# A change to a kernel

A Trainium2 kernel in Tile for eight cores. Each change is traced through the code before it is run; then its result is given, and at the end why.

## The inputs

From the reference program:

~~~python
kernel_name = 'mk_adaln_d2_jaxref_r4_a226e6'
~~~

The reference program's inputs, by name, type and shape, before any split over the cores:

~~~text
L0_attn_x: bfloat16 [8, 1024, 256]
L0_attn_W_query: bfloat16 [256, 256]
L0_attn_W_key: bfloat16 [256, 256]
L0_attn_W_value: bfloat16 [256, 256]
L0_attn_W_proj: bfloat16 [256, 256]
L0_attn_b_proj: bfloat16 [256]
L0_ffn_W_r: bfloat16 [256, 256]
L0_ffn_W_k: bfloat16 [256, 256]
L0_ffn_W_v: bfloat16 [256, 256]
L0_ffn_mu_r: bfloat16 [256]
L0_ffn_mu_k: bfloat16 [256]
L0_c: bfloat16 [8, 256]
L0_wmod: bfloat16 [256, 1536]
L1_attn_Wq: bfloat16 [256, 256]
L1_attn_Wk: bfloat16 [256, 256]
L1_attn_Wv: bfloat16 [256, 256]
L1_attn_Wo: bfloat16 [256, 256]
L1_ffn_W: bfloat16 [256, 256]
L1_ffn_b: bfloat16 [256]
L1_ffn_lora_down: bfloat16 [4, 100]
L1_ffn_lora_up: bfloat16 [50, 4]
L1_ffn_down_aux: bfloat16 [100, 256]
L1_ffn_up_aux: bfloat16 [256, 50]
L1_c: bfloat16 [8, 256]
L1_wmod: bfloat16 [256, 1536]
~~~

## The kernel

This version passes the check below.

~~~python
import contextlib
import numpy as np
import ml_dtypes
import concourse.bass as bass
from concourse import mybir
F32 = mybir.dt.float32
BF16 = mybir.dt.bfloat16
ALU = mybir.AluOpType
ACTF = mybir.ActivationFunctionType
ET = mybir.EngineType
CORES = ("core_a", "core_b", "hbm")
T = 1024
D = 256
CH = 256
NCH = T // CH
LAG = 2
WARM = (12, 2, 2, 1)
SUM_MIN, SUM_MAX = 1e-25, 1e25
def input_shard_spec():
    return {
        "L0_attn_x": (CORES, None, None),
        "L0_c": (CORES, None),
        "L1_c": (CORES, None),
    }
def _bf(a):
    return np.asarray(a, np.float32).astype(ml_dtypes.bfloat16)
def _constants():
    p = np.arange(128)
    sub = p % 32
    loc = np.arange(CH)
    hi, lo = (loc // 32) * 32, loc % 32
    pos_q = np.zeros((128, CH), np.float32)
    pos_k = np.zeros((128, CH), np.float32)
    for a, v in ((20, -hi), (21, -lo), (22, -hi), (23, -lo)):
        pos_q[sub == a] = v
    for a, v in ((16, hi), (17, lo), (18, hi), (19, lo)):
        pos_k[sub == a] = v
    pos_k[(sub == 24) | (sub == 25)] = 1.0
    slopes = (2.0 ** (-8.0 * np.arange(1, 17, dtype=np.float32) / 16)).astype(np.float32)
    s_hi = _bf(slopes).astype(np.float32)
    s_lo = _bf(slopes - s_hi).astype(np.float32)
    add = np.zeros((128, 2, 4, NCH), np.float32)
    for oe in range(4):
        o, e = divmod(oe, 2)
        for r in range(4):
            h = 8 * o + 2 * r + e
            for c in range(NCH):
                b = 32 * r
                add[b + 16 : b + 18, 0, oe, c] = s_hi[h]
                add[b + 18 : b + 20, 0, oe, c] = s_lo[h]
                add[[b + 20, b + 22], 0, oe, c] = -CH * c
                add[[b + 16, b + 18], 1, oe, c] = CH * c
                add[b + 20 : b + 22, 1, oe, c] = s_hi[h]
                add[b + 22 : b + 24, 1, oe, c] = s_lo[h]
    cf = np.zeros((128, 56), np.float32)
    cf[:, 48] = (sub == 24) | (sub == 25)
    cf[:, 49] = 1.0
    cf[16 * np.arange(8), 40 + np.arange(8)] = 1.0
    cf[:, 0:32] = add.reshape(128, 32)
    cf[:, 32] = (sub < 16)
    cf[:, 33] = (sub >= 16)
    cf[:, 34:38] = -0.5
    cb = np.zeros((128, 128 + 128 + 2 * CH + 64 + 128), np.float32)
    cb[:, 0:128] = np.eye(128)
    cb[0, 128:256] = 1.0
    cb[32, 128:256] = 1.0
    cb[:, 256 : 256 + CH] = pos_q
    cb[:, 256 + CH : 256 + 2 * CH] = pos_k
    cb[:, 256 + 2 * CH : 256 + 2 * CH + 16] = 1.0
    cb[:, 256 + 2 * CH + 48 : 256 + 2 * CH + 64] = 1.0
    cb[:, -128:] = np.where(np.arange(128)[None, :] > np.arange(128)[:, None], -1e30, 0.0)
    inv = 1.0 / 10000.0 ** (np.arange(0, 16, 2, dtype=np.float32) / 16)
    ang = np.arange(T, dtype=np.float32)[None, :] * inv[p % 8][:, None].astype(np.float32)
    trig = np.stack([np.cos(ang), np.sin(ang)], axis=1)
    return cf.astype(np.float32), _bf(cb), _bf(trig)
def _units(l):
    per = CH // 128
    units = [(c, 0, per) for c in range(NCH)]
    return units if l == 0 else units[:-1] + [(NCH - 1, b, 1) for b in range(per)]
def _bins(unit):
    c, b0, nb = unit
    bins, cur, used = [], [], 0
    first = c * (CH // 128) + b0
    for kb in list(range(first, first + nb)) + list(range(first)):
        q0 = max(0, 128 * (kb - first))
        w = 128 * nb - q0
        if used + w > 512:
            bins.append((cur, used))
            cur, used = [], 0
        cur.append((kb, used, q0, w, kb >= first))
        used += w
    bins.append((cur, used))
    return bins
class _Fillers:
    def __init__(self):
        self.items, self.done, self.ready, self.credit, self.now = [], set(), set(), 0.0, 0
    def add(self, label, g, pieces, deadline, after=(), attention=None, free=False, at=0):
        it = dict(key=(deadline, len(self.items)), label=label, g=g, left=pieces, after=after, attention=attention, at=at, free=free)
        self.items.append(it)
        self.items.sort(key=lambda x: x["key"])
    def runnable(self, free):
        return [
            it for it in self.items
            if it["free"] == free and it["at"] <= self.now and all(a in self.done for a in it["after"])
            and (it["attention"] is None or it["attention"] in self.ready)
        ]
    def advance(self, it):
        free = it["free"]
        try:
            n = next(it["g"]) or 0
        except StopIteration:
            self.items.remove(it)
            self.done.add(it["label"])
            return False
        it["at"], it["free"] = self.now + abs(n), n < 0
        if not free:
            it["left"] -= 1
        return not free
    def slot(self, now, second):
        self.now = now
        if not second:
            rate, sofar = 0.0, 0
            for it in self.items:
                sofar += max(it["left"], 1)
                rate = max(rate, sofar / max(it["key"][0] - now, 1))
            self.credit = min(self.credit + rate, 3.0)
        while any([self.advance(it) or True for it in self.runnable(True)]):
            pass
        if self.credit >= 1.0 and self.pump():
            self.credit -= 1.0
            return True
        return False
    def pump(self, limit=None):
        while True:
            for it in self.runnable(True):
                self.advance(it)
            run = [it for it in self.runnable(False) if limit is None or it["key"] <= limit]
            if not run:
                return False
            if self.advance(run[0]):
                return True
    def flush(self, label):
        now = self.now
        while any(it["label"] == label or label is None for it in self.items):
            if not self.pump(next((it["key"] for it in self.items if it["label"] == label), None)):
                self.now += 0.5
        self.now = now
class _Kernel:
    def __init__(self, tc, ins, out, tables, safe):
        self.tc, self.nc, self.ins, self.out, self.tables, self.safe = tc, tc.nc, ins, out, tables, safe
    def misc(self, shape, dt=F32):
        if not self.startup and not self.spare:
            return self.ps_misc.tile(shape, dt, name="misc")
        t = self.ps_s.tile([128, 2, 512], F32, name="st")[:, 0, :]
        t = t if dt == F32 else t.bitcast(dt)
        if len(shape) == 3:
            t = t[:, 0 : shape[1] * shape[2]].rearrange("p (a b) -> p a b", a=shape[1])
        elif len(shape) == 4:
            t = t[:, 0 : shape[1] * shape[2] * shape[3]].rearrange("p (a b c) -> p a b c", a=shape[1], b=shape[2])
        return t
    def load_consts(self):
        nc, sb, ins = self.nc, self.const, self.ins
        cf, cb, trig = self.tables
        self.x_in = []
        x = ins["L0_attn_x"]
        for c in range(NCH):
            t = sb.tile([128, CH // 128, D], BF16, name=f"xin{c}")
            self.x_in.append(t)
        xv = x[0, :, :].rearrange("(c b p) d -> c p b d", p=128, b=CH // 128)
        nc.sync.dma_start(out=self.x_in[0][:], in_=xv[0])
        self.cf = sb.tile([128, 56], F32, name="cf")
        nc.sync.dma_start(out=self.cf[:], in_=cf[:, :])
        self.cb = sb.tile([128, cb.shape[1]], BF16, name="cb")
        self.cvec = []
        for l in range(2):
            t = sb.tile([128, 2], BF16, name=f"cvec{l}")
            nc.scalar.dma_start(out=t[:], in_=ins[f"L{l}_c"][0, :].rearrange("(k p) -> p k", p=128))
            self.cvec.append(t)
            if l == 0:
                nc.scalar.dma_start(out=self.cb[:], in_=cb[:, :])
                nc.scalar.activation(self.primed[:], self.zeros[:, 0:2], ACTF.Tanh)
        self.wmod = []
        for l in range(2):
            self.wmod.append(sb.tile([128, 2, 6 * D], BF16, name=f"wmod{l}"))
        wv = [ins[f"L{l}_wmod"][:, :].rearrange("(k p) n -> p k n", p=128) for l in range(2)]
        nc.sync.dma_start(out=self.wmod[0][:, :, 0:512], in_=wv[0][:, :, 0:512])
        self.ident = self.cb[:, 0:128]
        self.sel = self.cb[:, 128:256]
        self.pos = [self.cb[:, 256 : 256 + CH], self.cb[:, 256 + CH : 256 + 2 * CH]]
        self.ones = [self.cb[:, 256 + 2 * CH + 32 * e : 256 + 2 * CH + 32 * e + 32] for e in range(2)]
        self.w = {}
        def load(eng, name, k=2):
            t = sb.tile([128, k, D], BF16, name="w_" + name)
            eng.dma_start(out=t[:], in_=ins[name][:, :].rearrange("(k p) n -> p k n", p=128))
            self.w[name] = t
        load(nc.sync, "L0_attn_W_query")
        load(nc.scalar, "L0_attn_W_key")
        nc.sync.dma_start(out=self.x_in[1][:], in_=xv[1])
        load(nc.scalar, "L0_attn_W_value")
        nc.scalar.dma_start(out=self.x_in[2][:], in_=xv[2])
        nc.sync.dma_start(out=self.x_in[3][:], in_=xv[3])
        nc.sync.dma_start(out=self.wmod[0][:, :, 512:], in_=wv[0][:, :, 512:])
        load(nc.sync, "L0_attn_W_proj")
        for n in ("L0_ffn_W_r", "L0_ffn_W_k", "L0_ffn_W_v"):
            load(nc.sync, n)
        self.mu = sb.tile([128, 2, 2], BF16, name="mu")
        for i, n in enumerate(("L0_ffn_mu_r", "L0_ffn_mu_k")):
            nc.sync.dma_start(out=self.mu[:, i, :], in_=ins[n][:].rearrange("(k p) -> p k", p=128))
        self.bias_in = sb.tile([1, 2, D], BF16, name="bias_in")
        nc.sync.dma_start(out=self.bias_in[0:1, 0, :], in_=ins["L0_attn_b_proj"][:].rearrange("(o n) -> o n", o=1))
        nc.sync.dma_start(out=self.bias_in[0:1, 1, :], in_=ins["L1_ffn_b"][:].rearrange("(o n) -> o n", o=1))
        nc.sync.dma_start(out=self.wmod[1][:], in_=wv[1])
        for n in ("L1_attn_Wq", "L1_attn_Wk", "L1_attn_Wv", "L1_attn_Wo", "L1_ffn_W"):
            load(nc.sync, n)
        self.trig = sb.tile([128, 2, T], BF16, name="trig")
        nc.sync.dma_start(out=self.trig[:], in_=trig[:, :, :])
        self.ldnT = sb.tile([100, 4], BF16, name="ldnT")
        nc.sync.dma_start(out=self.ldnT[:], in_=ins["L1_ffn_lora_down"][:, :].rearrange("r k -> k r"))
        self.lup = sb.tile([50, 4], BF16, name="lup")
        nc.sync.dma_start(out=self.lup[:], in_=ins["L1_ffn_lora_up"][:, :])
        self.dna = sb.tile([100, D], BF16, name="dna")
        nc.sync.dma_start(out=self.dna[:], in_=ins["L1_ffn_down_aux"][:, :])
        self.upa = sb.tile([128, 2, 50], BF16, name="upa")
        nc.sync.dma_start(out=self.upa[:], in_=ins["L1_ffn_up_aux"][:, :].rearrange("(k p) n -> p k n", p=128))
        self.V = [[sb.tile([128, CH // 128, 384], BF16, name=f"V{l}{c}") for c in range(NCH)] for l in range(2)]
        self.wpad = [sb.tile([128, 2, 4, 4, 32], BF16, name=f"wpad{i}") for i in range(2)]
        nc.vector.memset(self.wpad[0][:], 0.0)
        nc.vector.memset(self.wpad[1][:], 0.0)
        self.brow = [sb.tile([128, D], BF16, name=f"brow{l}") for l in range(2)]
        self.headselb = sb.tile([128, 8], BF16, name="headselb")
        if not self.safe:
            self.good = sb.tile([128, 2 * CH // 128 * 8], F32, name="good")
        self.pad_values(0, 0)
        self.half = self.cf[:, 34:38]
        self.maxrow = self.cf[:, 48:49]
        self.maskb = self.cb[:, cb.shape[1] - 128 :]
    def pad_values(self, l, c):
        self.nc.gpsimd.memset(self.V[l][c][:].rearrange("p b (m x) -> p (b m) x", x=48)[:, :, 16:32], 0.0)
    def late_consts(self):
        nc = self.nc
        for c in range(1, NCH):
            self.pad_values(0, c)
        for l in range(2):
            nc.gpsimd.memset(self.brow[l][:], 0.0)
        nc.gpsimd.tensor_copy(self.headselb[:], self.cf[:, 40:48])
        if not self.safe:
            nc.gpsimd.memset(self.good[:], 1.0)
        for c in range(NCH):
            self.pad_values(1, c)
    def silu(self, l):
        nc, sb = self.nc, self.const
        th = sb.tile([128, 2], F32, name=f"mth{l}")
        nc.scalar.activation(th[:], self.cvec[l][:], ACTF.Tanh, scale=0.5)
        sf = sb.tile([128, 2], F32, name=f"sf_{l}")
        nc.vector.scalar_tensor_tensor(sf[:], th[:], 1.0, self.cvec[l][:], ALU.add, ALU.mult)
        s2 = sb.tile([128, 2], BF16, name=f"s2_{l}")
        nc.vector.tensor_copy(s2[:], sf[:])
        self.s2f[l] = sf
        self.s2[l] = s2
        self.modc[l] = sb.tile([128, 8], F32, name=f"modc{l}")
    def modulation(self, l, part):
        nc, sb = self.nc, self.const
        s2, wm = self.s2[l], self.wmod[l]
        ps = self.misc([128, 2, CH])
        todo = [x for j, x in enumerate(((0, 0), (1, 2), (3, 4), (4, 6))) if (j >= 2) == (part == 1)]
        for src, dst in todo:
            for k in range(2):
                for kk in range(2):
                    nc.tensor.matmul(
                        ps[:, 0, dst + k : dst + k + 1], wm[:, kk, src * D + k * 128 : src * D + k * 128 + 128],
                        s2[:, kk : kk + 1], start=kk == 0, stop=kk == 1,
                    )
        for src, dst in todo:
            one = 1.0 if src in (1, 4) else 0.0
            nc.vector.tensor_scalar(self.modc[l][:, dst : dst + 2], ps[:, 0, dst : dst + 2], 0.5, one, ALU.mult, ALU.add)
        if part == 0:
            return
        yield
        s2b = self.wk.tile([128, 3, 2, 128], BF16, name="s2b", bufs=1)
        rest = self.s2f[l]
        for i in range(3):
            nc.gpsimd.tensor_copy(s2b[:, i], rest[:].unsqueeze(2).to_broadcast([128, 2, 128]))
            if i < 2:
                nxt = sb.tile([128, 2], F32, name=f"s2r{l}{i}")
                nc.gpsimd.tensor_tensor(nxt[:], rest[:], s2b[:, i, :, 0], ALU.subtract)
                rest = nxt
        ps = self.misc([128, 2, D])
        for g, src in enumerate((2, 5)):
            for i in range(3):
                for kk in range(2):
                    nc.tensor.matmul(ps[:, g, :], s2b[:, i, kk, :], wm[:, kk, src * D : src * D + D], start=i + kk == 0, stop=i + kk == 3)
        a = self.wk.tile([128, 2, D], F32, name="gate_a", bufs=1)
        s = self.wk.tile([128, 2, D], F32, name="gate_s", bufs=1)
        self.gate[l] = sb.tile([128, 2, D], F32, name=f"gate{l}")
        nc.vector.tensor_scalar(s[:], ps[:], 0.0, 2.0, ALU.is_ge, ALU.mult)
        nc.vector.scalar_tensor_tensor(a[:], s[:], -1.0, ps[:], ALU.add, ALU.mult)
        nc.vector.tensor_scalar(a[:], a[:], 0.5, 0.25, ALU.mult, ALU.max)
        nc.vector.scalar_tensor_tensor(self.gate[l][:], s[:], -1.0, a[:], ALU.add, ALU.mult)
        g = self.gate[l][0:1, l, :]
        t = self.wk.tile([1, D], F32, name="brow_t", bufs=1)
        nc.gpsimd.tensor_tensor(t[:], self.bias_in[0:1, l, :], g, ALU.mult)
        nc.gpsimd.tensor_copy(self.brow[l][0:1, :], t[:])
        nc.gpsimd.tensor_tensor(self.brow[l][32:33, :], t[:], self.brow[l][0:1, :], ALU.subtract)
    def mu_columns(self):
        nc, sb = self.nc, self.const
        self.omu = sb.tile([128, 2, 2], F32, name="omu")
        self.muf = sb.tile([128, 2, 2], F32, name="muf")
        nc.vector.tensor_scalar(self.omu[:], self.mu[:], -1.0, 1.0, ALU.mult, ALU.add)
        nc.vector.tensor_copy(self.muf[:], self.mu[:])
    def prep_wpad(self, i):
        n = ("L0_attn_W_query", "L0_attn_W_key")[i]
        for e in range(2):
            src = self.w[n][:].rearrange("p k (o r e d) -> p (k o) r e d", o=2, r=4, e=2, d=16)[:, :, :, e, :]
            dst = self.wpad[i][:].rearrange("p k (o e) r x -> p (k o) e r x", o=2, e=2)[:, :, e, :, 0:16]
            self.nc.vector.tensor_copy(dst, src)
    def transposed(self, name):
        ps = self.misc([128, 2, D], BF16)
        w = self.w[name]
        for k in range(2):
            for o in range(2):
                self.nc.tensor.transpose(ps[:, k, o * 128 : o * 128 + 128], w[:, o, k * 128 : k * 128 + 128], self.ident)
        return ps
    def prep_ffn0(self):
        nc, sb = self.nc, self.const
        wp = sb.tile([128, 2, D], BF16, name="wproj0")
        nc.gpsimd.tensor_tensor(wp[:], self.w["L0_attn_W_proj"][:], self.gate[0][:, 0:1, :].to_broadcast([128, 2, D]), ALU.mult)
        self.wproj[0] = wp
        yield
        muf, omu = self.muf, self.omu
        self.wshift = []
        for i, n in enumerate(("L0_ffn_W_r", "L0_ffn_W_k")):
            ps = self.transposed(n)
            wt = sb.tile([128, 2, 2, D], BF16, name=f"wshift{i}")
            tw = self.wk.tile([128, 2, D], BF16, name="tw", bufs=1)
            nc.vector.tensor_copy(tw[:], ps[:])
            for k in range(2):
                nc.vector.tensor_scalar(wt[:, 0, k, :], tw[:, k, :], muf[:, i, k : k + 1], None, ALU.mult)
                nc.vector.tensor_scalar(wt[:, 1, k, :], tw[:, k, :], omu[:, i, k : k + 1], None, ALU.mult)
            self.wshift.append(wt)
            yield
        ps = self.transposed("L0_ffn_W_v")
        wt = sb.tile([128, 2, D], BF16, name="wvT")
        g = self.gate[0][:, 1:2, :].to_broadcast([128, 2, D])
        nc.vector.scalar_tensor_tensor(wt[:], ps[:], 0.5, g, ALU.mult, ALU.mult)
        self.wvT = wt
        yield
    def prep_l1(self):
        nc, sb = self.nc, self.const
        self.w1 = {}
        for n in ("L1_attn_Wq", "L1_attn_Wk"):
            ps = self.transposed(n)
            wt = sb.tile([128, 2, D], BF16, name="t_" + n)
            wr = sb.tile([128, 2, D], BF16, name="r_" + n)
            nc.vector.tensor_copy(wt[:], ps[:])
            pv = wt[:].rearrange("p k (h s d) -> p (k h) s d", s=2, d=8)
            rv = wr[:].rearrange("p k (h s d) -> p (k h) s d", s=2, d=8)
            nc.vector.tensor_scalar(rv[:, :, 0, :], pv[:, :, 1, :], -1.0, None, ALU.mult)
            nc.vector.tensor_copy(rv[:, :, 1, :], pv[:, :, 0, :])
            self.w1[n] = (wt, wr)
            if self.safe:
                pads = []
                for j, t in enumerate((wt, wr)):
                    p = sb.tile([128, 2, 4, 4, 32], BF16, name=f"pad_{n}{j}")
                    nc.gpsimd.memset(p[:], 0.0)
                    for e in range(2):
                        src = t[:].rearrange("p k (o r e d) -> p (k o) r e d", o=2, r=4, e=2, d=16)[:, :, :, e, :]
                        nc.vector.tensor_copy(p[:].rearrange("p k (o e) r x -> p (k o) e r x", o=2, e=2)[:, :, e, :, 0:16], src)
                    pads.append(p)
                self.w1[n] = pads
            yield
        ps = self.transposed("L1_attn_Wv")
        wt = sb.tile([128, 2, D], BF16, name="t_wv1")
        nc.vector.tensor_copy(wt[:], ps[:])
        self.w1["v"] = wt
        yield
        yield from self.modulation(1, 0) or ()
        yield
        yield from self.modulation(1, 1)
        yield 1.5
        ps = self.transposed("L1_attn_Wo")
        wt = sb.tile([128, 2, D], BF16, name="t_wo1")
        nc.vector.tensor_tensor(wt[:], ps[:], self.gate[1][:, 0:1, :].to_broadcast([128, 2, D]), ALU.mult)
        self.wproj[1] = wt
        yield
        ps = self.misc([128, 512])
        nc.tensor.matmul(ps[0:4, 0:D], self.ldnT[:], self.dna[:], start=True, stop=True)
        a = sb.tile([4, D], BF16, name="lora_a")
        nc.vector.tensor_copy(a[:], ps[0:4, 0:D])
        yield
        ps = self.misc([128, 1024], BF16)
        for k in range(2):
            nc.tensor.transpose(ps[0:50, k * 128 : k * 128 + 128], self.upa[:, k, :], self.ident)
        upT = sb.tile([50, D], BF16, name="upT")
        nc.vector.tensor_copy(upT[:], ps[0:50, 0:D])
        yield 1
        ps = self.misc([128, 512])
        nc.tensor.matmul(ps[0:4, 0:D], self.lup[:], upT[:], start=True, stop=True)
        bt = sb.tile([4, D], BF16, name="lora_b")
        nc.vector.tensor_copy(bt[:], ps[0:4, 0:D])
        yield
        ps = self.misc([128, 2, D])
        w = self.w["L1_ffn_W"]
        for k in range(2):
            nc.tensor.matmul(ps[:, k, :], a[:, k * 128 : k * 128 + 128], bt[:], start=k == 0, stop=False, skip_group_check=True)
        for k in range(2):
            for o in range(2):
                nc.tensor.matmul(
                    ps[:, k, o * 128 : o * 128 + 128], w[:, o, k * 128 : k * 128 + 128], self.ident,
                    start=False, stop=True, skip_group_check=True,
                )
        wt = sb.tile([128, 2, D], BF16, name="wtot")
        nc.vector.tensor_tensor(wt[:], ps[:], self.gate[1][:, 1:2, :].to_broadcast([128, 2, D]), ALU.mult)
        self.wtot = wt
        yield
    def layernorm(self, xt, mod, l, dst, off):
        nc, wk = self.nc, self.wk
        nb = xt.shape[1]
        st = wk.tile([128, nb, 6], F32, name="bnst")
        mv = wk.tile([128, nb, 2], F32, name="bnmv")
        for b in range(nb):
            nc.vector.bn_stats(st[:, b, :], xt[:, b, :])
            nc.vector.bn_aggr(mv[:, b, :], st[:, b, :])
        ve = wk.tile([128, nb], F32, name="ve")
        nc.vector.tensor_scalar(ve[:], mv[:, :, 1], 1e-5, None, ALU.add)
        rs = wk.tile([128, nb], F32, name="rs")
        nc.gpsimd.tensor_tensor(rs[:], ve[:], self.half[:, 0:nb], ALU.pow)
        yield -1
        xh = wk.tile([128, nb, D], BF16, name="xh")
        for b in range(nb):
            nc.vector.tensor_scalar(xh[:, b, :], xt[:, b, :], mv[:, b, 0:1], rs[:, b : b + 1], ALU.subtract, ALU.mult)
        yield 2
        ps = self.misc([128, 2, CH], BF16)
        for k in range(2):
            for b in range(nb):
                nc.tensor.transpose(ps[:, k, b * 128 : b * 128 + 128], xh[:, b, k * 128 : k * 128 + 128], self.ident)
        mc = self.modc[l]
        for k in range(2):
            nc.vector.tensor_scalar(
                dst[:, k, off : off + 128 * nb], ps[:, k, 0 : 128 * nb], mc[:, 4 * mod + 2 + k : 4 * mod + 3 + k],
                mc[:, 4 * mod + k : 4 * mod + 1 + k], ALU.mult, ALU.add,
            )
        yield 1
    def stage_a(self, l, c):
        nc = self.nc
        hT = self.wk.tile([128, 2, CH], BF16, name="hT")
        yield from self.layernorm(self.xres[l][c], 0, l, hT, 0)
        if l == 0:
            for o in range(2):
                for i in range(2):
                    ps = self.misc([128, 2, CH])
                    for e in range(2):
                        for k in range(2):
                            nc.tensor.matmul(ps[:, e, :], self.wpad[i][:, k, 2 * o + e].rearrange("p r x -> p (r x)"), hT[:, k, :], start=k == 0, stop=k == 1)
                    for e in range(2):
                        t = self.const.tile([128, CH], BF16, name=f"qk0_{i}{o}{e}{c}")
                        col = (i * 4 + 2 * o + e) * NCH + c
                        nc.vector.scalar_tensor_tensor(t[:], ps[:, e, :], self.cf[:, col : col + 1], self.pos[i], ALU.add, ALU.add)
                        self.qk[0][i][(c, o, e)] = t
                    yield
                if o == 0:
                    self.values_of(l, c, hT)
                    yield
            return
        else:
            cs = self.trig[:, 0, c * CH : c * CH + CH]
            sn = self.trig[:, 1, c * CH : c * CH + CH]
            for i, n in enumerate(("L1_attn_Wq", "L1_attn_Wk")):
                wt, wr = self.w1[n]
                for oe in range(4 if self.safe else 0):
                    o, e = divmod(oe, 2)
                    ps = self.misc([128, 2, CH])
                    for j, ww in enumerate((wt, wr)):
                        for k in range(2):
                            nc.tensor.matmul(ps[:, j, :], ww[:, k, oe].rearrange("p r x -> p (r x)"), hT[:, k, :], start=k == 0, stop=k == 1)
                    t1 = self.wk.tile([128, CH], BF16, name="rope1")
                    t2 = self.wk.tile([128, CH], BF16, name="rope2")
                    nc.vector.tensor_tensor(t1[:], ps[:, 0, :], cs, ALU.mult)
                    nc.vector.tensor_tensor(t2[:], ps[:, 1, :], sn, ALU.mult)
                    t = self.const.tile([128, CH], BF16, name=f"{'kq'[1 - i]}1_{o}{e}{c}")
                    nc.vector.tensor_tensor(t[:], t1[:], t2[:], ALU.add)
                    if i == 1:
                        nc.vector.tensor_scalar(t[:], t[:], self.maxrow, None, ALU.add)
                    self.qk[1][i][(c, o, e)] = t
                    yield
                for o in range(0 if self.safe else 2):
                    ps = self.misc([128, 2, CH])
                    for j, ww in enumerate((wt, wr)):
                        for k in range(2):
                            nc.tensor.matmul(ps[:, j, :], ww[:, k, o * 128 : o * 128 + 128], hT[:, k, :], start=k == 0, stop=k == 1)
                    t12 = self.wk.tile([128, 2, CH], BF16, name="rope")
                    nc.vector.tensor_tensor(t12[:], ps[:], self.trig[:, :, c * CH : c * CH + CH], ALU.mult)
                    t1, t2 = t12[:, 0, :], t12[:, 1, :]
                    if i == 1:
                        t = self.const.tile([128, CH], BF16, name=f"k1_{o}{c}")
                        nc.vector.tensor_tensor(t[:], t1, t2, ALU.add)
                        self.qk[1][1][(c, o, 0)] = self.qk[1][1][(c, o, 1)] = t
                    else:
                        t3 = self.wk.tile([128, CH], BF16, name="rope3")
                        nc.vector.tensor_tensor(t3[:], t1, t2, ALU.add)
                        for e in range(2):
                            t = self.const.tile([128, CH], BF16, name=f"q1_{o}{e}{c}")
                            nc.vector.tensor_scalar(t[:], t3[:], self.cf[:, 32 + e : 33 + e], None, ALU.mult)
                            self.qk[1][0][(c, o, e)] = t
                    yield
        self.values_of(l, c, hT)
        yield
    def values_of(self, l, c, hT):
        nc = self.nc
        wv = self.w["L0_attn_W_value"] if l == 0 else self.w1["v"]
        nb = CH // 128
        ps = self.misc([128, nb, D])
        for b in range(nb):
            for k in range(2):
                nc.tensor.matmul(ps[:, b, :], hT[:, k, b * 128 : b * 128 + 128], wv[:, k, :], start=k == 0, stop=k == 1)
        dst = self.V[l][c][:].rearrange("p b (m e d) -> p (b m) e d", e=3, d=16)
        src = ps[:].rearrange("p b (m e d) -> p (b m) e d", e=2, d=16)
        nc.vector.tensor_copy(dst[:, :, 0:3:2, :], src)
    def steps(self, l, unit):
        bins = _bins(unit)
        out = []
        for o in range(2):
            group = {}
            for e in range(2):
                for bi, (pieces, used) in enumerate(bins):
                    first = e == 0 and bi == 0
                    last = e == 1 and bi == len(bins) - 1
                    out.append((l, unit, o, e, pieces, used, first, last, group))
        return out
    def scores(self, step):
        nc = self.nc
        l, (c, b0, nb), o, e, pieces, used, first, last, group = step
        per = CH // 128
        qt = self.qk[l][0][(c, o, e)][:, 128 * b0 : 128 * (b0 + nb)]
        pts = []
        step_halves = ((0, 1), (2, 3)) if self.tight else ((0, 1, 2, 3),)
        for rows in step_halves:
            sts = {r // 2: self.ps_s.tile([128, 2, 512], F32, name="st") for r in rows[::2]}
            for kb, off, q0, w, diag in pieces:
                kt = self.qk[l][1][(kb // per, o, e)]
                kc = (kb % per) * 128
                for r in rows:
                    nc.tensor.matmul(
                        sts[r // 2][:, r % 2, off : off + w], kt[32 * r : 32 * r + 32, kc : kc + 128],
                        qt[32 * r : 32 * r + 32, q0 : q0 + w], start=True, stop=True,
                    )
            for st in sts.values():
                pt = self.ppool.tile([128, 2, 512], BF16, name="pt")
                nc.scalar.activation(pt[:, :, 0:used], st[:, :, 0:used], ACTF.Exp, scale=0.25)
                pts.append(pt)
            yield pts
    def mask(self, step, pts):
        for pt in pts:
            for kb, off, q0, w, diag in step[4]:
                if diag:
                    self.nc.gpsimd.affine_select(
                        pt[:, :, off : off + 128], pt[:, :, off : off + 128], pattern=[[0, 2], [1, 128]],
                        compare_op=ALU.is_ge, fill=0.0, base=0, channel_multiplier=-1,
                    )
    def keep_warm(self, n):
        acc = self.open_acc
        if acc is None:
            acc = self.ps_acc.tile([128, 2, CH], F32, name="acc")
        for _ in range(n):
            self.nc.tensor.matmul(
                acc[:].rearrange("p e q -> p (e q)"), self.zeros[:, 0:128], self.zeros[:], start=self.open_acc is None, stop=True, skip_group_check=True
            )
    def values(self, step, pts):
        nc = self.nc
        l, unit, o, e, pieces, used, first, last, group = step
        per = CH // 128
        if first:
            group["acc"] = self.ps_acc.tile([128, 2, CH], F32, name="acc")
        acc = group["acc"]
        for i, (kb, off, q0, w, diag) in enumerate(pieces):
            for which in range(2):
                for r in range(4):
                    v0 = 48 * (4 * o + r) + 16 * e
                    lhs = self.V[l][kb // per][:, kb % per, v0 : v0 + 32] if which == 0 else self.ones[e]
                    nc.tensor.matmul(
                        acc[32 * r : 32 * r + 32, which, q0 : q0 + w], lhs, pts[r // 2][:, r % 2, off : off + w],
                        start=first and i + which == 0, stop=True, skip_group_check=True,
                        tile_position=(0, 32 * r),
                    )
        self.open_acc = None if last else acc
        if last:
            ac = self.wk.tile([128, 2, CH], BF16, name="acs", bufs=6)
            w = 128 * unit[2]
            nc.vector.tensor_copy(ac[:, :, 0:w], acc[:, :, 0:w])
            self.acs[(l, unit, o)] = ac
    def normalise(self, l, unit, os):
        nc, wk = self.nc, self.wk
        nb, no = unit[2], len(os)
        ps = self.misc([128, no, nb, 8])
        for i, o in enumerate(os):
            for b in range(nb):
                nc.tensor.matmul(ps[:, i, b, :], self.acs[(l, unit, o)][:, 1, b * 128 : b * 128 + 128], self.headselb[:], start=True, stop=True)
        rc = wk.tile([128, no, nb, 8], BF16, name="rc")
        with nc.allow_low_precision("softmax reciprocals in bf16"):
            nc.vector.reciprocal(rc[:], ps[:])
        if not self.safe:
            sums, good = ps[:].rearrange("p o b h -> p (o b h)"), self.good[:, 0 : no * nb * 8]
            nc.vector.scalar_tensor_tensor(good, sums, SUM_MIN, good, ALU.is_ge, ALU.mult)
            nc.vector.scalar_tensor_tensor(good, sums, SUM_MAX, good, ALU.is_le, ALU.mult)
        rx = wk.tile([128, no, nb, 128], BF16, name="rx")
        nc.gpsimd.tensor_copy(
            rx[:].rearrange("p o b (h d) -> p (o b h) d", d=16), rc[:].rearrange("p o b h -> p (o b h)").unsqueeze(2).to_broadcast([128, 8 * no * nb, 16])
        )
        last = (l, unit) == (1, self.units[-1]) and 1 in os
        if last:
            self.keep_warm(4)
        yield 1.5
        if last and not self.safe:
            self.exchange_good()
        ps = self.misc([128, no, nb * 128])
        for i in range(no):
            for b in range(nb):
                nc.tensor.matmul(
                    ps[:, i, b * 128 : b * 128 + 128], rx[:, i, b, :], self.ident,
                    start=True, stop=True,
                )
        cx = wk.tile([128, 2, CH], BF16, name="ctx", bufs=3)
        for i, o in enumerate(os):
            nc.vector.tensor_tensor(cx[:, o, 0 : nb * 128], self.acs[(l, unit, o)][:, 0, 0 : nb * 128], ps[:, i, :], ALU.mult)
            self.ctxn[(l, unit, o)] = cx
        yield 1
    def rowmax(self, l, c):
        nc, wk = self.nc, self.wk
        per = CH // 128
        for o in range(2):
            for e in range(2):
                qt = self.qk[l][0][(c, o, e)]
                mt = wk.tile([128, per, 128], BF16, name="mt")
                nc.gpsimd.memset(mt[:], 0.0)
                for b in range(per):
                    for r in range(4):
                        rows = slice(32 * r, 32 * r + 32)
                        st = self.ps_s.tile([128, 2, 512], F32, name="st")
                        flat = st[:].rearrange("p a b -> p (a b)")
                        total = 0
                        for ck in range(c + 1):
                            w = CH if ck < c else 128 * (b + 1)
                            kt = self.qk[l][1][(ck, o, e)]
                            nc.tensor.matmul(
                                flat[:, total : total + w], qt[rows, 128 * b : 128 * b + 128], kt[rows, 0:w],
                                start=True, stop=ck < c, skip_group_check=True,
                            )
                            total += w
                        nc.tensor.matmul(flat[:, total - 128 : total], self.ident, self.maskb, start=False, stop=True, skip_group_check=True)
                        m = wk.tile([128, 1], F32, name="rm")
                        nc.vector.tensor_reduce(m[:], flat[:, 0:total], mybir.AxisListType.X, ALU.max)
                        hi, lo = (mt[:, b, 32 * r + i : 32 * r + i + 1] for i in (24, 25))
                        nc.vector.tensor_scalar(hi, m[:], -1.0, None, ALU.mult)
                        nc.vector.scalar_tensor_tensor(lo, m[:], -1.0, hi, ALU.mult, ALU.subtract)
                ps = self.misc([128, 2, CH], BF16)
                for b in range(per):
                    nc.tensor.transpose(ps[:, 0, 128 * b : 128 * b + 128], mt[:, b, :], self.ident)
                nc.vector.tensor_tensor(qt[:], ps[:, 0, :], qt[:], ALU.add)
    def exchange_good(self):
        nc, wk, cc = self.nc, self.wk, self.cc
        g = wk.tile([128, 1], F32, name="good1")
        nc.vector.tensor_reduce(g[:], self.good[:], mybir.AxisListType.X, ALU.min)
        ps = self.misc([128, 2, CH])
        nc.tensor.matmul(ps[:, 0, 0:1], self.cf[:, 49:50].to_broadcast([128, 128]), g[:], start=True, stop=True)
        mine = wk.tile([128, 8], F32, name="good2")
        nc.vector.tensor_copy(mine[:], ps[:, 0, 0:1].to_broadcast([128, 8]))
        inc = cc.remote_dma_broadcast_einops(self.goods[:], mine[:], remote_sem=cc.sems[len(self.units)], repeat="R p f -> S p R f")
        cc.wait_inc(cc.sems[len(self.units)], inc, acquire=[self.goods[:]])
        worst = wk.tile([128, 1], F32, name="good3")
        nc.vector.tensor_reduce(worst[:], self.goods[:], mybir.AxisListType.XY, ALU.min)
        nc.vector.tensor_scalar(self.bad[:], worst[:], 127.5, None, ALU.is_lt)
    def stage_c(self, l, unit, os=(0, 1)):
        nc, wk = self.nc, self.wk
        c, b0, nb = unit
        yield from self.normalise(l, unit, os)
        ps = self.misc([128, nb, D])
        for b in range(nb):
            for o in range(2):
                nc.tensor.matmul(ps[:, b, :], self.ctxn[(l, unit, o)][:, o, b * 128 : b * 128 + 128], self.wproj[l][:, o, :], start=o == 0, stop=o == 1 and l == 1)
            if l == 0:
                nc.tensor.matmul(ps[:, b, :], self.sel, self.brow[0][:], start=False, stop=True)
        if (l, unit) == (1, self.units[-1]):
            self.keep_warm(8)
        x1 = wk.tile([128, nb, D], F32, name="x1")
        nc.vector.tensor_tensor(x1[:], ps[:], self.xres[l][c][:, b0 : b0 + nb, :], ALU.add)
        if l == 0:
            h2 = wk.tile([128, 2, CH + 4], BF16, name="h2", bufs=3)
            yield from self.layernorm(x1, 1, 0, h2, 2)
            if c == 0:
                nc.gpsimd.memset(h2[:, :, 1:2], 0.0)
            else:
                nc.gpsimd.tensor_copy(h2[:, :, 1:2], self.h2prev[:, :, CH + 1 : CH + 2])
            self.h2prev = h2
            self.marks.add(f"h{c}")
            ps = self.misc([128, 2, CH])
            for m in range(2):
                i = 0
                for s in range(2):
                    for k in range(2):
                        nc.tensor.matmul(ps[:, m, :], self.wshift[1][:, s, k, m * 128 : m * 128 + 128], h2[:, k, 2 - s : 2 - s + CH], start=i == 0, stop=i == 3)
                        i += 1
            kr = wk.tile([128, 2, CH], BF16, name="kr")
            nc.vector.tensor_scalar(kr[:], ps[:], 0.0, None, ALU.max)
            k2 = wk.tile([128, 2, CH], BF16, name="k2")
            nc.gpsimd.tensor_tensor(k2[:], kr[:], kr[:], ALU.mult)
            yield
            ps = self.misc([128, nb, D])
            for b in range(nb):
                i = 0
                for s in range(2):
                    for k in range(2):
                        nc.tensor.matmul(ps[:, b, :], h2[:, k, 2 - s + b * 128 : 2 - s + b * 128 + 128], self.wshift[0][:, s, k, :], start=i == 0, stop=i == 3)
                        i += 1
            th = wk.tile([128, nb, D], F32, name="th")
            nc.scalar.activation(th[:], ps[:], ACTF.Tanh, scale=0.5)
            yield
            ps = self.misc([128, nb, D])
            for b in range(nb):
                for k in range(2):
                    nc.tensor.matmul(ps[:, b, :], k2[:, k, b * 128 : b * 128 + 128], self.wvT[:, k, :], start=k == 0, stop=k == 1)
            t = wk.tile([128, nb, D], F32, name="ffo")
            nc.vector.scalar_tensor_tensor(t[:], th[:], 1.0, ps[:], ALU.add, ALU.mult)
            x2 = self.const.tile([128, nb, D], F32, name=f"xres1_{c}")
            nc.gpsimd.tensor_tensor(x2[:], t[:], x1[:], ALU.add)
            self.xres[1].append(x2)
            yield -1
        else:
            h2 = wk.tile([128, 2, CH], BF16, name="h2b")
            yield from self.layernorm(x1, 1, 1, h2, 0)
            ps = self.misc([128, nb, D])
            for b in range(nb):
                for k in range(2):
                    nc.tensor.matmul(ps[:, b, :], h2[:, k, b * 128 : b * 128 + 128], self.wtot[:, k, :], start=k == 0, stop=False)
                nc.tensor.matmul(ps[:, b, :], self.sel, self.brow[1][:], start=False, stop=True)
            outb = self.outb[unit]
            nc.vector.tensor_tensor(outb[:], ps[:], x1[:], ALU.add)
            if not self.safe:
                self.send(unit)
            yield
    def send(self, unit):
        nc, cc, every = self.nc, self.cc, self.every[unit]
        sem = cc.sems[self.units.index(unit)]
        c, b0, nb = unit
        inc = cc.remote_dma_broadcast_einops(
            every[:].rearrange("p r b d -> p r (b d)"), self.outb[unit][:].rearrange("p b d -> p (b d)"),
            remote_sem=sem, repeat="R p f -> S p R f",
        )
        cc.wait_inc(sem, inc, acquire=[every[:]])
        t0 = c * CH + 128 * b0
        dst = self.out[:, t0 : t0 + 128 * nb, :].rearrange("r (b p) d -> p r b d", p=128)
        for b in range(nb):
            nc.sync.dma_start(out=dst[:, :, b, :], in_=every[:, :, b, :])
    def run(self, bad=None):
        self.bad, self.units = bad, _units(1)
        if not self.safe:
            return self.compute()
        with self.tc.tile_pool(name="outs", bufs=1) as pool:
            self.outb = {u: pool.tile([128, u[2], D], BF16, name=f"outb{u[0]}{u[1]}") for u in self.units}
            self.compute()
            with self.tc.tile_pool(name="land", bufs=1) as land:
                self.every = {u: land.tile([128, 8, u[2], D], BF16, name=f"every{u[0]}{u[1]}") for u in self.units}
                shared = [t[:] for t in self.every.values()]
                with self.tc.collective(replica_groups=[list(range(8))], shared_outs=shared, sems=len(shared)) as self.cc:
                    for u in self.units:
                        self.send(u)
    def compute(self):
        tc, nc = self.tc, self.nc
        self.s2f, self.s2, self.modc, self.gate, self.wproj = {}, {}, {}, {}, {}
        self.qk = [[{}, {}], [{}, {}]]
        self.open_acc = None
        self.startup, self.spare, self.tight = True, False, False
        self.ctxn, self.acs = {}, {}
        self.xres = [None, []]
        with (
            tc.tile_pool(name="const", bufs=1) as self.const,
            tc.tile_pool(name="wk", bufs=2) as self.wk,
            tc.tile_pool(name="pp", bufs=7) as self.ppool,
            tc.tile_pool(name="ps_s", bufs=3, space=bass.MemoryType.PSUM) as self.ps_s,
            tc.tile_pool(name="ps_acc", bufs=1, space=bass.MemoryType.PSUM) as self.ps_acc,
            tc.tile_pool(name="ps_misc", bufs=1, space=bass.MemoryType.PSUM) as self.ps_misc,
        ):
            if not self.safe:
                self.outb = {u: self.const.tile([128, u[2], D], BF16, name=f"outb{u[0]}{u[1]}") for u in self.units}
                self.every = {u: self.const.tile([128, 8, u[2], D], BF16, name=f"every{u[0]}{u[1]}") for u in self.units}
                self.goods = self.const.tile([128, 8, 8], F32, name="goods")
                shared = [*self.every.values(), self.goods]
                gather = tc.collective(replica_groups=[list(range(8))], shared_outs=[t[:] for t in shared], sems=len(shared))
            else:
                gather = contextlib.nullcontext()
            self.zeros = self.const.tile([128, 2 * CH], BF16, name="zeros")
            nc.vector.memset(self.zeros[:], 0.0)
            self.primed = self.const.tile([128, 2], F32, name="primed")
            self.load_consts()
            self.xres[0] = self.x_in
            with (
                gather as self.cc,
                tc.block(name="main", schedule_with_timeline_sim=True),
                tc.manual_schedule(engines={ET.PE}),
            ):
                early = [self.stage_a(0, c) for c in range(NCH)]
                with tc.manual_schedule(engines={ET.DVE, ET.Pool}):
                    self.keep_warm(WARM[0])
                    next(early[0])
                    next(early[0])
                    self.silu(0)
                    for _ in self.modulation(0, 0) or ():
                        pass
                    self.keep_warm(WARM[1])
                    self.prep_wpad(0)
                    next(early[0])
                    self.prep_wpad(1)
                    self.keep_warm(WARM[2])
                    next(early[1])
                    next(early[0])
                    next(early[0])
                    next(early[1])
                    next(early[2])
                    next(early[3])
                    self.silu(1)
                    self.mu_columns()
                self.late_consts()
                self.startup = False
                work = _Fillers()
                self.marks = work.done
                steps, start, end = [], {}, {}
                for l in range(2):
                    for u in _units(l):
                        start.setdefault((l, u[0]), len(steps))
                        steps += self.steps(l, u)
                        end[l, u] = len(steps)
                total = len(steps) + LAG
                work.add("a00", early[0], 3, 1)
                work.add("a01", early[1], 6, 3)
                for c in range(2, NCH):
                    work.add(f"a0{c}", early[c], 6, start[0, c] - 1, free=True)
                work.add("m", self.modulation(0, 1), 2, start[1, 0] - 12)
                work.add("p0", self.prep_ffn0(), 4, start[1, 0] - 10, ("m",))
                work.add("c00", self.stage_c(0, _units(0)[0]), 7, start[1, 0] - 8, ("p0",), (0, _units(0)[0]))
                work.add("p1", self.prep_l1(), 13, start[1, 0] - 6)
                work.add("a10", self.stage_a(1, 0), 6, start[1, 0] - 1, ("p1", "c00"), free=True)
                for c in range(1, NCH):
                    work.add(f"c0{c}", self.stage_c(0, _units(0)[c]), 7, start[1, c] - 9, (f"h{c - 1}",), (0, _units(0)[c]))
                    work.add(f"a1{c}", self.stage_a(1, c), 6, start[1, c] - 2, (f"c0{c}", f"a1{c - 1}"), free=True)
                for u in self.units[:-1]:
                    work.add(f"c1{u}", self.stage_c(1, u), 5, total, ("p1",), (1, u), at=start[1, NCH - 1] - 4)
                u = self.units[-1]
                end[1, u, 0] = (end[1, u] + end[1, self.units[-2]]) // 2
                work.add("n", self.normalise(1, u, (0,)), 2, total, (), (1, u, 0))
                work.add("c1", self.stage_c(1, u, (1,)), 5, total, ("p1", "n"), (1, u))
                queue, finished = [], []
                for i in range(total):
                    if i == 2:
                        self.startup = True
                        work.flush("a00")
                        self.startup = False
                    if i < len(steps):
                        l, c = steps[i][0], steps[i][1][0]
                        if start[l, c] == i > 0:
                            self.startup = True
                            work.flush(f"a{l}{c}")
                            if self.safe:
                                self.rowmax(l, c)
                            self.startup = False
                        half = self.scores(steps[i])
                        pts = next(half)
                    else:
                        half = iter(())
                    if queue:
                        self.mask(*queue[-1])
                    if i >= LAG:
                        st, old = queue.pop(0)
                        self.values(st, old)
                        finished += [(i + 1, k) for k in end if end[k] == i - LAG + 1]
                    else:
                        self.keep_warm(WARM[3])
                    for _ in half:
                        pass
                    if i < len(steps):
                        queue.append((steps[i], pts))
                    self.tight = False
                    for second in range(2):
                        if work.slot(i + 0.5 * second, second == 1):
                            self.spare = not self.spare
                    self.spare = False
                    while finished and (finished[0][0] <= i or i == total - 1):
                        work.ready.add(finished.pop(0)[1])
                self.startup = True
                work.flush(None)
def kernel(tc, ins, outs):
    nc = tc.nc
    tables = [nc.inline_tensor(t, f"{n}_tab") for n, t in zip(("cf", "cb", "trig"), _constants())]
    with tc.tile_pool(name="flag", bufs=1) as pool:
        bad = pool.tile([128, 1], mybir.dt.int32, name="bad")
        _Kernel(tc, ins, outs[0], tables, safe=False).run(bad)
        flag = nc.values_load(bad[0:1, 0:1], min_val=0, max_val=1)
        with tc.If(flag > 0, preferred_fallthrough_block=False):
            _Kernel(tc, ins, outs[0], tables, safe=True).run()
~~~

## The check

Each version is built for the chip and then run in the instruction-level simulator with its race detector on. The run must end, and the outputs must be finite and agree with the reference within bounds. A version can fail by a data race, a semaphore race, a deadlock, NaN or inf, wrong values, a read of memory that it has not written, or a refusal by the build. The simulator fills memory that was never written with NaN and refuses most reads of bytes that still belong to an earlier tile. Tile gives a tile its slot at its first write; tiles of one tag take their slots in the order in which the code first writes them, while other ready work may be reordered; a deadlock over slots is found when the kernel is built.

## Change 1, to the kernel above

~~~diff
--- before.py
+++ after.py
@@ -376,7 +376,6 @@
         yield from self.modulation(1, 0) or ()
         yield
         yield from self.modulation(1, 1)
-        yield 1.5
         ps = self.transposed("L1_attn_Wo")
         wt = sb.tile([128, 2, D], BF16, name="t_wo1")
         nc.vector.tensor_tensor(wt[:], ps[:], self.gate[1][:, 0:1, :].to_broadcast([128, 2, D]), ALU.mult)
@@ -835,11 +834,11 @@
                 work.add("m", self.modulation(0, 1), 2, start[1, 0] - 12)
                 work.add("p0", self.prep_ffn0(), 4, start[1, 0] - 10, ("m",))
                 work.add("c00", self.stage_c(0, _units(0)[0]), 7, start[1, 0] - 8, ("p0",), (0, _units(0)[0]))
-                work.add("p1", self.prep_l1(), 13, start[1, 0] - 6)
+                work.add("p1", self.prep_l1(), 12, start[1, 0] - 6)
                 work.add("a10", self.stage_a(1, 0), 6, start[1, 0] - 1, ("p1", "c00"), free=True)
                 for c in range(1, NCH):
-                    work.add(f"c0{c}", self.stage_c(0, _units(0)[c]), 7, start[1, c] - 9, (f"h{c - 1}",), (0, _units(0)[c]))
-                    work.add(f"a1{c}", self.stage_a(1, c), 6, start[1, c] - 2, (f"c0{c}", f"a1{c - 1}"), free=True)
+                    work.add(f"c0{c}", self.stage_c(0, _units(0)[c]), 7, start[1, c] - 6, (f"h{c - 1}",), (0, _units(0)[c]))
+                    work.add(f"a1{c}", self.stage_a(1, c), 6, start[1, c] - 1, (f"c0{c}", f"a1{c - 1}"), free=True)
                 for u in self.units[:-1]:
                     work.add(f"c1{u}", self.stage_c(1, u), 5, total, ("p1",), (1, u), at=start[1, NCH - 1] - 4)
                 u = self.units[-1]
~~~

### Trace

1. Hunks, in order.
   - `prep_l1` loses `yield 1.5` between `modulation(1, 1)` and `transposed("L1_attn_Wo")`. This touches tag `misc` and the tiles `gate1` and `t_wo1`.
   - The piece count of `p1` goes from 13 to 12.
   - The deadlines of `c0{c}` go from start-9 to start-6, and those of `a1{c}` from start-2 to start-1. This moves the emission order of `stage_c` and `stage_a`, with tags `x1`, `xh`, `acs`, `ctx`, `misc` and `st`. No semaphore, shape or index changes.

2. Does the merged `p1` piece read `gate1` too early? `self.gate[l] = sb.tile(...)` and its DVE write stand before the Wo multiply in code, so the dependency remains. The gate PSUM tile is freed by DVE reads that need no later PE work. The piece only stalls.

3. Step numbers. A layer-0 unit c has 4(c+1) steps, so start[1,c] = 40, 44, 52, 64 and total = 82. The new deadlines are c01 38, a10 39, a11 43, c02 46, a12 51, c03 58, a13 63. The `c1` items may start at 60. Prerequisites `h{c-1}`, `c0{c}`, `a1{c-1}` are keyed before each flushed label, so no flush starves.

4. Fast version (`safe=False`), running `slot` by hand.
   - c00 runs from 14.5 to 23, p1 ends at 26.5, c01 ends at 36, c02 at 46, c03 at 55, a13 at 62.
   - The `acs` slots (6) suffice: the tile of unit (2,0,2) for o=0 at i=59 needs c03's, read at 47.
   - Call the layer-1 units u0, u1, u2. u0 and u1 write `x1` at 65 and 65.5 and finish at 69 and 69.5. u2 becomes ready only at 67 and writes `x1` after that. Two slots of `x1` hold.

5. `kernel` also builds `_Kernel(..., safe=True)` under `tc.If`, with the same filler order code. There `stage_a(1, c)` runs `range(4 if self.safe else 0)`, giving 10 paid pieces against the declared 6. Does the timing still keep `x1` to two?
   - a10 takes its tenth piece at 38. c02 starts at 39, and its P8 is at 46.5.
   - c03 starts at 47, writes `x1` at 49.5 and ends at 55.5.
   - a13 emits `xh` at 56.5 and its transposes at 58.5. It stays runnable from 59.5, ahead of every `c1` by key, with credit 3 at 60.

6. Credit from there, with rate = remaining pieces / (82 - now).
   - 61: 2.381, two spent, 0.381. 62: 1.781 to 0.781. 63: 2.255 to 0.255. At 64 the flush ends a13.
   - 64: 1.755, u0 normalise, next at 65.5.
   - 65: 2.284, u1 normalise; 65.5, u0 context; 0.284 left.
   - 66: 1.784; at 66.5 u0 writes `x1`; 0.784 left.
   - 67: 2.318, u1 context; 67.5, u2 normalise; 0.318 left.
   - 68: 1.818, u1 writes `x1`; 0.818 left.
   - 69: 2.356, u2 context; 69.5, u0 transposes (`yield 1`, next at 70.5); 0.356 left.
   - 70: 1.856. u0 waits for 70.5 and u1 for 71, so u2 emits its projection and `x1`; 0.856 left.
   - 70.5: credit is below 1, so nothing is emitted.
   - 71: u0, first by key, emits its final matmuls.

7. What holds the slots then? `wk` has `bufs=2`, so the third `x1` (u2) waits for u0's `x1`. Its last reader is `nc.vector.tensor_tensor(outb[:], ps[:], x1[:], ALU.add)`, which needs the matmuls emitted at 71.

8. Do those matmuls have a free PSUM tile? `self.spare = False` closes every step, so the first slot of 70 and the first slot of 71 both take `self.ps_misc`, with one buffer. u2's projection `ps` sits in it, and its only reader is `nc.vector.tensor_tensor(x1[:], ps[:], ...)`, the write that waits in step 7.

9. The cycle: u0's final matmul waits for `misc`; `misc` waits for u2's `x1` write; that waits for u0's `x1` slot; that waits for u0's final matmul. Tags are first written in code order and PE is under `manual_schedule`, so reordering DVE work cannot break it. An alternate `st` tile would have, but only a paid second slot at 70.5 takes one.

10. Remaining places: `xh`, `rx` and `ctx` stay within their slots or follow key order, and no PSUM tile is read across a yield. No unwritten read or new operand appears.

11. Ranking: the slot cycle in the safe build is fixed by deterministic emission and would be found at build, whether or not the branch is taken. The forecast is a deadlock; the residual doubt is the hand-run credit arithmetic.

Verdict before the run: it deadlocks (chance of passing: 22 in 100).

### Result

The version deadlocked.

~~~text
concourse.bass_interp.DeadlockException: Deadlock detected!
Tile x1_10606 (needed by I-10607, InstTensorTensor from kernel.py::683) is waiting for a slot of tag 'x1' (without tag= or offset=, a tile's tag is its name) of pool 'wk' (bufs=2); all of that tag's slots are held by x1_10333, x1_10469.
Tile misc_10666 (needed by I-10667, InstMatmult from kernel.py::731) is waiting for a slot of tag 'misc' (without tag= or offset=, a tile's tag is its name) of pool 'ps_misc' (bufs=1); all of that tag's slots are held by misc_10601.
If the tiles on a line above must be live at the same time, raise bufs= for their tag or give some of them another tag.
Core 0, ins I-10611, InstBNStats from kernel.py::420 deadlocked waiting for instruction I-10607, InstTensorTensor from kernel.py::683 to complete in instruction I-10611
Core 0, ins I-10612, InstBNStatsAggregate from kernel.py::421 deadlocked waiting for instruction I-10611, InstBNStats from kernel.py::420 to complete in instruction I-10612
Core 0, ins I-10613, InstBNStats from kernel.py::420 deadlocked waiting for instruction I-10607, InstTensorTensor from kernel.py::683 to complete in instruction I-10613
Core 0, ins I-10614, InstBNStatsAggregate from kernel.py::421 deadlocked waiting for instruction I-10613, InstBNStats from kernel.py::420 to complete in instruction I-10614
Core 0, ins I-10616, InstTensorScalarPtr from kernel.py::423 deadlocked waiting for instruction I-10612, InstBNStatsAggregate from kernel.py::421 to complete in instruction I-10616
Core 0, ins I-10616, InstTensorScalarPtr from kernel.py::423 deadlocked waiting for instruction I-10614, InstBNStatsAggregate from kernel.py::421 to complete in instruction I-10616
Core 0, ins I-10618, InstTensorTensor from kernel.py::425 deadlocked waiting for instruction I-10616, InstTensorScalarPtr from kernel.py::423 to complete in instruction I-10618
[cut]
~~~

## Trying a fix

Steps 7 to 9 found it: `x1_10606` is u2's write, `x1_10333` and `x1_10469` belong to u0 and u1, `misc_10601` is u2's projection, and `misc_10666` is u0's final product. The safe build needs a third `x1` slot; later deadlines stay.

~~~diff
--- before.py
+++ after.py
@@ -680,5 +680,5 @@
         if (l, unit) == (1, self.units[-1]):
             self.keep_warm(8)
-        x1 = wk.tile([128, nb, D], F32, name="x1")
+        x1 = wk.tile([128, nb, D], F32, name="x1", bufs=3 if self.safe else 2)
         nc.vector.tensor_tensor(x1[:], ps[:], self.xres[l][c][:, b0 : b0 + nb, :], ALU.add)
         if l == 0:
~~~

With a third slot u2's `x1` write runs at once and frees `misc`, so u0's final matmuls proceed. The fourth `x1` comes after 74, when u0 has finished. `xh`, `h2b`, `acs` and `ctx` are released by earlier pieces. The slot costs 2 KiB per partition, only in the safe build, which lacks `every` in `compute`; the fuller fast build is unchanged. A fault hidden behind the first one is the remaining risk. Chance of passing: 88 in 100.

The patched version passed the check.

The pass confirms that the third slot breaks the cycle; the patched version was not run on a chip. Only the safe build's slot count changed, so the message came from that build, and the fast build needed no change. The patch cures the fault for the check. It gives up 2 KiB per partition in the safe build and no part of the change. The declared 6 pieces against ten paid ones stay there as they are in the kernel at the top, which passes.

## Why change 1 failed

The deciding rule is in the check's text and the message: the next tile of a full tag waits for a release, and tiles of one tag are first written in code order. Two such tags can therefore wait on each other. In the kernel at the top, the earlier deadlines, the 13 and the `yield 1.5` likely kept u0's last piece ahead of u2's `x1`; none of them was run separately.

On a chip. The build stops while the instructions are being ordered, so no program exists and nothing reaches a chip.

The trace in hindsight. The forecast was right, and steps 6 to 9 decided it. Recounted: starts 40, 44, 52, 64 and total 82 hold, as do the credits of step 6, the ten paid pieces and u2 at 67. The fast-build timings of step 4, and those of step 5 up to 49.5, print no credit arithmetic and were not recounted. The pass of the patched version, whose only difference lies in the safe build, places the deadlock there, as step 11 expected. The two runs bear out the order of the pieces, but do not check each number.

To carry over. When deadlines, piece counts or delays of an emission scheduler change, replay the emission order for every build of the kernel. Compare the number of live tiles with `bufs` for each tag, and look for two single-order tags that wait on each other.
